# A change to a kernel

A Trainium2 kernel in raw Bass. Each change is traced through the code before it is run; then its result is given, and at the end why.

## The inputs

From the reference program:

~~~python
kernel_name = 'mk_cond_resid_d4_seqx_r4_8db887'
~~~

The reference program's inputs, by name, type and shape:

~~~text
x: float32 [4, 512, 256]
cond_8: float32 [4, 8]
L0_cond_weight: float32 [8, 256, 256]
L0_cond_mask: float32 [256, 256]
L0_cond_bias: float32 [256]
L1_cond_W_up: float32 [8, 512, 256]
L1_cond_b_up: float32 [8, 512]
L1_cond_W_gate: float32 [8, 512, 256]
L1_cond_b_gate: float32 [8, 512]
L1_cond_W_down: float32 [8, 256, 512]
L1_cond_b_down: float32 [8, 256]
L2_cond_skill_gate: float32 [8, 256, 1024]
L2_cond_skill_up: float32 [8, 256, 1024]
L2_cond_skill_down: float32 [8, 1024, 256]
L2_cond_shared_gate: float32 [256, 1024]
L2_cond_shared_up: float32 [256, 1024]
L2_cond_shared_down: float32 [1024, 256]
L3_cond_W_base: float32 [256, 256]
L3_cond_b_base: float32 [256]
L3_cond_As: float32 [8, 16, 256]
L3_cond_Bs: float32 [8, 256, 16]
~~~

## The kernel

This version passes the check below. Parts that the changes do not touch are left out, as marked.

~~~python
from contextlib import ExitStack
import numpy as np
import concourse.bass as bass
from concourse import mybir
F32 = mybir.dt.float32
F32R = mybir.dt.float32r
I32 = mybir.dt.int32
BF16 = mybir.dt.bfloat16
ALU = mybir.AluOpType
ACT = mybir.ActivationFunctionType
AX = mybir.AxisListType
P = 128
B, T, D = 4, 512, 256
E = 8
CB = D // P
H1, H2 = 512, 1024
TILES1, TILES2 = H1 // P, H2 // P
UNITS2 = 3
WT = 3 * D
DOWN0 = 2 * D
W0_PIECES = [(m, first, 2) for m in range(CB) for first in range(0, E, 2)][:-1] + [(1, 6, 1), (1, 7, 1)]
PE_EXPERTS = 5
RAW = 8
SPLIT = 4
AHEAD = 2
RANK = 16
LORA_SCALE = 32.0 / RANK
MOE_SCALE = 1.0 / 12
WARMUP = 16
ROUTE_OFF = -3.0e38
C_COND, C_REP, C_B0, C_B3, C_REV, NCOLS = 0, 32, 36, 38, 40, 64
BU, BG, BD, NB1 = 0, TILES1, 2 * TILES1, 2 * TILES1 + CB
BLOCKS = [(1, 0, 0), (2, 0, 0), (2, 0, 1)]
for row in range(1, B):
    BLOCKS += [(1, row, 0), (2, row - 1, 2), (2, row, 0), (2, row, 1)]
BLOCKS += [(2, B - 1, 2)]
SIZE = [TILES1 if layer == 1 else TILES2 for layer, _, _ in BLOCKS]
FIRST = [sum(SIZE[:k]) for k in range(len(BLOCKS))]
NT = sum(SIZE)
TILES = [(n, k, i, *BLOCKS[k]) for k in range(len(BLOCKS)) for i, n in enumerate(range(FIRST[k], FIRST[k] + SIZE[k]))]
def block_at(layer, row, unit=0):
    return BLOCKS.index((layer, row, unit))
def build(nc, x_d, w0_d, mask_d, w1_d, b1_d, w2_d, base_d, lora_a_d, lora_b_d, out_d):
    ctx = ExitStack()
    with ctx:
        def sb(name, shape, dt=F32):
            return ctx.enter_context(nc.sbuf_tensor(name, shape, dt))
        def psum(name, shape):
            return ctx.enter_context(nc.psum_tensor(name, shape, F32))
        def sem(name):
            return ctx.enter_context(nc.semaphore(name))
        primed = sb("primed", [P, len(BLOCKS) + 1])
        rep_scaled = sb("rep_scaled", [P, B])
        b1 = sb("b1", [P, B, NB1])
        r_eq = sb("r_eq", [P, B, E])
        r_rank = sb("r_rank", [P, B, E])
        r_one = sb("r_one", [P, 2, B, E])
        r_cond2 = sb("r_cond2", [P, B, E])
        r_exp = sb("r_exp", [P, B, E])
        r_prob = sb("r_prob", [P, B, E])
        r_max = sb("r_max", [P, 2, B])
        r_pick = sb("r_pick", [P, 2, B])
        r_sum = sb("r_sum", [P, B])
        r_inv = sb("r_inv", [P, B])
        r_two = sb("r_two", [P, 2, B])
        r_tot = sb("r_tot", [P, B])
        r_w = sb("r_w", [P, B, UNITS2])
        r_w12 = sb("r_w12", [P, B, UNITS2])
        unit_w = sb("unit_w", [P, B, UNITS2])
        expert_f = sb("expert_f", [P, 2, B])
        expert = sb("expert", [P, 2 * B], I32)
        sb("fill", [P, 72])
        x = sb("x", [P, B, CB, T])
        x_hi = sb("x_hi", [P, B * CB * T], F32R)
        x_lo = sb("x_lo", [P, B * CB * T], F32R)
        x0_hi = sb("x0_hi", [P, 2 * CB * T], F32R)
        x0_lo = sb("x0_lo", [P, 2 * CB * T], F32R)
        act = sb("act", [P, 2, T])
        hid = sb("hid", [P, 2, T])
        hid_hi = sb("hid_hi", [P, 2, T], F32R)
        hid_lo = sb("hid_lo", [P, 2, T], F32R)
        raw = sb("raw", [P, RAW, WT])
        w_hi = sb("w_hi", [P, SPLIT, WT], F32R)
        w_lo = sb("w_lo", [P, SPLIT, WT], F32R)
        cols_w0 = sb("cols_w0", [P, NCOLS + CB * E * D])
        mask = sb("mask", [P, CB * D])
        w0_sum = sb("w0_sum", [P, CB * D])
        w0_masked = sb("w0_masked", [P, CB * D])
        w0_hi = sb("w0_hi", [P, CB * D], F32R)
        w0_lo = sb("w0_lo", [P, CB * D], F32R)
        base = sb("base", [P, CB * D])
        w3 = sb("w3", [P, B, CB * D])
        w3_hi = sb("w3_hi", [P, B, CB * D], F32R)
        w3_lo = sb("w3_lo", [P, B, CB * D], F32R)
        diag = sb("diag", [P, E, P])
        lora_bw_hi = sb("lora_bw_hi", [P, B, D], F32R)
        lora_bw_lo = sb("lora_bw_lo", [P, B, D], F32R)
        lora_a = sb("lora_a", [P, D])
        lora_a_hi = sb("lora_a_hi", [P, D], F32R)
        lora_a_lo = sb("lora_a_lo", [P, D], F32R)
        lora_b = sb("lora_b", [P, D])
        zeros = sb("zeros", [P, 2 * P], BF16)
        ident = sb("ident", [P, P])
        act_ps = psum("act_ps", [P, 2, T])
        lin_ps = psum("lin_ps", [P, 2, T])
        acc_ps = psum("acc_ps", [P, CB, T])
        aux_ps = psum("aux_ps", [P, CB, T])
        x0_in = [sem(f"x0_in{c}") for c in range(CB)]
        x_in = [sem(f"x_in{b}") for b in range(B)]
        w0_in = [sem(f"w0_in{q}") for q in range(len(W0_PIECES))]
        mask_in = sem("mask_in")
        b1_in = [sem(f"b1_in{b}") for b in range(B)]
        lora_b_in = sem("lora_b_in")
        lora_a_in = sem("lora_a_in")
        base_in = sem("base_in")
        raw_in = [sem(f"raw_in{s}") for s in range(RAW)]
        out_stored = sem("out_stored")
        route = sem("route")
        route_exp = sem("route_exp")
        expert_ready = sem("expert_ready")
        ident_ready = sem("ident_ready")
        zeros_ready = sem("zeros_ready")
        primed_ready = sem("primed_ready")
        diag_ready = sem("diag_ready")
        w0_row0_done = sem("w0_row0_done")
        w0_step = sem("w0_step")
        w0_part_step = sem("w0_part_step")
        x1_part_added = sem("x1_part_added")
        x1_part_hi = sem("x1_part_hi")
        w0_masked_ready = sem("w0_masked_ready")
        w0_hi_ready = sem("w0_hi_ready")
        w0_lo_ready = sem("w0_lo_ready")
        l0_done = sem("l0_done")
        l0_added = sem("l0_added")
        x_hi_ready = [sem(f"x_hi_ready{layer}") for layer in range(4)]
        x_lo_ready = [sem(f"x_lo_ready{layer}") for layer in range(4)]
        w_hi_ready = sem("w_hi_ready")
        w_hi_c0_ready = sem("w_hi_c0_ready")
        w_lo_ready = sem("w_lo_ready")
        w_lo_c0_ready = [sem(f"w_lo_c0_ready{n}") for n in range(2)]
        act_done = sem("act_done")
        lin_done = sem("lin_done")
        act_ready = sem("act_ready")
        hid_ready = sem("hid_ready")
        hid_hi_ready = sem("hid_hi_ready")
        hid_lo_ready = sem("hid_lo_ready")
        down_done = sem("down_done")
        half_done = sem("half_done")
        unit_added = sem("unit_added")
        rep_scaled_ready = sem("rep_scaled_ready")
        lora_bw_ready = sem("lora_bw_ready")
        lora_bw_hi_ready = sem("lora_bw_hi_ready")
        lora_bw_lo_ready = sem("lora_bw_lo_ready")
        lora_a_hi_ready = sem("lora_a_hi_ready")
        lora_a_lo_ready = sem("lora_a_lo_ready")
        lora_done = sem("lora_done")
        w3_lora_ready = sem("w3_lora_ready")
        w3_ready = sem("w3_ready")
        w3_hi_ready = sem("w3_hi_ready")
        w3_lo_ready = sem("w3_lo_ready")
        l3_done = sem("l3_done")
        l3_added = sem("l3_added")
        x_flat = x[:, :, :, :].rearrange("p b c t -> p (b c t)")
        cols = cols_w0[:, 0:NCOLS]
        w0 = cols_w0[:, NCOLS:NCOLS + CB * E * D].rearrange("p (m e d) -> p m e d", m=CB, e=E)
        def x_part(t, b, c):
            return t[:, (b * CB + c) * T:(b * CB + c + 1) * T]
        def x_row(t, b):
            return t[:, b * CB * T:(b + 1) * CB * T]
        lora_bw = w3[:, :, 0:D]
        def w0_piece(m, g):
            return [q for q, (pm, first, count) in enumerate(W0_PIECES) if pm == m and first <= g < first + count][0]
        def w0_half(t, m):
            return t[:, m * CB * P:(m + 1) * CB * P]
        def cond(b, e):
            return cols[:, C_COND + b * E + e:C_COND + b * E + e + 1]
        def lora_bank(g):
            return [aux_ps[:, 0, :], aux_ps[:, 1, :], act_ps[:, 1, :], lin_ps[:, 1, :]][g]
        def l3_bank(b, m, t):
            if b < B - 1:
                return aux_ps[:, m, :]
            return [act_ps[:, 0, :], lin_ps[:, 0, :] if t == 0 else act_ps[:, 1, :]][m]
        L3_PIECES = [(b, m, 0, T) for b in range(B) for m in range(CB)][:-1] + [
            (B - 1, CB - 1, 0, T // 2), (B - 1, CB - 1, T // 2, T // 2)]
        def load_w0(queue, q):
            m, first, count = W0_PIECES[q]
            a = NCOLS + (m * E + first) * D if q else 0
            z = NCOLS + (m * E + first + count) * D
            queue.dma_start(cols_w0[:, a:z], w0_d[:, a:z]).then_inc(w0_in[q], 16)
        block = ctx.enter_context(nc.Block())
        @block.sync
        def _(sp):
            def load_tile(n, src):
                if n >= RAW:
                    sp.wait_ge(w_hi_ready, n - (RAW - 1))
                    sp.wait_ge(w_lo_ready, n - (RAW - 1))
                sp.dma_start(raw[:, n % RAW, :], src).then_inc(raw_in[n % RAW], 16)
            def store(first, end):
                for q in range(first, end):
                    b, m, t, count = L3_PIECES[q]
                    sp.wait_ge(l3_added, q + 1)
                    sp.dma_start(out_d[b, :, m, t:t + count], x[:, b, m, t:t + count]).then_inc(out_stored, 16)
            load_w0(sp, 0)
            load_w0(sp, 2)
            load_w0(sp, 6)
            sp.dma_start(mask[:, :], mask_d).then_inc(mask_in, 16)
# ... lines 207 to 209 left out
            load_w0(sp, 8)
            sp.wait_ge(expert_ready, 1)
            for n, k, i, layer, b, u in TILES:
                if i == 0 and (layer, b, u) == (2, 0, 1):
                    sp.wait_ge(expert_ready, 2)
                if i == 0 and u < 2:
                    e = sp.value_load(expert[0:1, u * B + b:u * B + b + 1], min_val=0, max_val=E - 1)
# ... lines 217 to 236 left out
        def _(pe):
            def product(out, hi, lo, cols_of, mov_hi, mov_lo, first, last, done=None, before=None):
                n = len(cols_of)
                for q, c in enumerate(cols_of):
                    if before is not None:
                        before(q)
                    pe.matmul(out, hi[:, c:c + P], mov_hi[q], start=first and q == 0, stop=False)
                    pe.matmul(out, hi[:, c:c + P], mov_lo[q], start=False, stop=False)
                    mm = pe.matmul(out, lo[:, c:c + P], mov_hi[q], start=False, stop=last and q == n - 1)
                if done is not None:
                    mm.then_inc(done, 1)
            def x_block(layer, b):
                def wait(c):
                    pe.wait_ge(x_hi_ready[layer], b * CB + c + 1)
                    pe.wait_ge(x_lo_ready[layer], b * CB + c + 1)
                return wait
            def up_block(n, c, xh, xl):
                hi, lo = w_hi[:, n % SPLIT, :], w_lo[:, n % SPLIT, :]
                pe.wait_ge(w_hi_ready, n + 1)
                if c == 0:
                    pe.wait_ge(act_ready, n - 1)
                pe.wait_ge(w_lo_ready, n + 1)
                product(act_ps[:, n % 2, :], hi, lo, [c * P], xh[c:c + 1], xl[c:c + 1], c == 0, c == CB - 1,
                        act_done if c == CB - 1 else None)
                if c == 0:
                    pe.wait_ge(hid_ready, n - 1)
                product(lin_ps[:, n % 2, :], hi, lo, [D + c * P], xh[c:c + 1], xl[c:c + 1], c == 0, c == CB - 1,
                        lin_done if c == CB - 1 else None)
            def first_tiles(c, steps):
                for n, kind in steps:
# ... lines 267 to 287 left out
                    if last:
                        ins.then_inc(lin_done, 1)
            def up(n, xh, xl, before=None):
                hi, lo = w_hi[:, n % SPLIT, :], w_lo[:, n % SPLIT, :]
                pe.wait_ge(w_hi_ready, n + 1)
                pe.wait_ge(w_lo_ready, n + 1)
                pe.wait_ge(act_ready, n - 1)
                if n == TILES1 + 1:
                    pe.wait_ge(w3_lora_ready, 3)
                product(act_ps[:, n % 2, :], hi, lo, [c * P for c in range(CB)], xh, xl, True, True, act_done, before)
                pe.wait_ge(hid_ready, n - 1)
                if n == TILES1 + 1:
                    pe.wait_ge(w3_lora_ready, B)
                product(lin_ps[:, n % 2, :], hi, lo, [D + c * P for c in range(CB)], xh, xl, True, True, lin_done)
            def down(n):
# ... lines 303 to 306 left out
                for m in range(CB):
# ... lines 308 to 311 left out
                    product(acc_ps[:, m, :], hi, lo, [DOWN0 + m * P], [hid_hi[:, n % 2, :]], [hid_lo[:, n % 2, :]],
                            i == 0, i == SIZE[k] - 1,
                            down_done if m == CB - 1 else half_done if split_end else None)
            def x_parts(b, hi=x_hi, lo=x_lo):
                return [x_part(hi, b, c) for c in range(CB)], [x_part(lo, b, c) for c in range(CB)]
            def sum_row0(m, experts, first, last):
                for g in experts:
                    if g == W0_PIECES[w0_piece(m, g)][1]:
                        pe.wait_ge(w0_in[w0_piece(m, g)], 16)
                    pe.wait_ge(diag_ready, g + 1)
                    mm = pe.matmul(acc_ps[:, m, 0:D], diag[:, g, :], w0[:, m, g, :], start=first and g == experts[0],
                                   stop=last and g == experts[-1])
                if last:
                    mm.then_inc(w0_row0_done, 1)
# ... lines 326 to 340 left out
            def layer0(b, m):
                xh, xl = x_parts(b % 2, x0_hi, x0_lo)
                if b == 1:
                    pe.wait_ge(w3_lora_ready, m + 1)
                pe.wait_ge(l0_added, (b - 1) * CB + m + 1)
                if b >= 2:
                    pe.wait_ge(l3_added, (b - 2) * CB + m + 1)
                pe.wait_ge(w0_hi_ready, b * CB + m + 1)
                pe.wait_ge(w0_lo_ready, b * CB + m + 1)
                product(aux_ps[:, m, :], w0_hi[:, :], w0_lo[:, :], [(m * CB + c) * P for c in range(CB)],
                        xh, xl, True, True, l0_done, x_block(0, b) if m == 0 else None)
            def lora(g):
                pair, c = g // 2, g % 2
# ... lines 354 to 367 left out
            def layer3(b, m):
                pe.wait_ge(w3_hi_ready, b + 1)
                pe.wait_ge(w3_lo_ready, b + 1)
                if b < B - 1:
                    pe.wait_ge(l0_added, (b + 2) * CB)
                xh, xl = x_parts(b)
                for _, _, t, count in [piece for piece in L3_PIECES if piece[:2] == (b, m)]:
                    product(l3_bank(b, m, t)[:, t:t + count], w3_hi[:, b, :], w3_lo[:, b, :],
                            [c * D + m * P for c in range(CB)], [v[:, t:t + count] for v in xh],
                            [v[:, t:t + count] for v in xl], True, True, l3_done, x_block(3, b) if m == 0 else None)
            def layer3_block(b, m, c):
                pe.wait_ge(w3_hi_ready, b + 1)
                pe.wait_ge(w3_lo_ready, b + 1)
                pe.wait_ge(l0_added, B * CB)
                x_block(3, b)(c)
                product(l3_bank(b, m, 0), w3_hi[:, b, :], w3_lo[:, b, :], [c * D + m * P], [x_part(x_hi, b, c)],
                        [x_part(x_lo, b, c)], c == 0, c == CB - 1, l3_done if c == CB - 1 else None)
            pe.wait_ge(zeros_ready, 1)
            for _ in range(WARMUP):
                pe.matmul(aux_ps[:, 1, 0:2 * P], zeros[:, 0:P], zeros[:, :], start=True, stop=True)
            sum_row0(0, range(PE_EXPERTS), True, True)
            sum_row0(1, (4, 5, 0, 1, 2, 3), True, False)
            layer0_row0(0, [("hh", 0), ("lh", 0)], True, False)
# ... lines 391 to 395 left out
            for n, k, i, layer, b, u in TILES[2:]:
# ... lines 397 to 402 left out
                else:
                    up(n, *x_parts(b), x_block(layer, b) if i == 0 else None)
                    if n < TILES1:
                        down(n - 2)
# ... lines 407 to 431 left out
        def _(act_e):
            def split_weights(n):
                act_e.wait_ge(raw_in[n % RAW], 16 * (n // RAW + 1))
                if n >= SPLIT:
                    act_e.wait_ge(down_done, n - (SPLIT - 1))
                act_e.activation(w_hi[:, n % SPLIT, :], raw[:, n % RAW, :], ACT.Copy).then_inc(w_hi_ready, 1)
            def split_weights0(part):
                if part == 0:
                    act_e.wait_ge(raw_in[0], 16)
                a, z = part * WT // 2, (part + 1) * WT // 2
                act_e.activation(w_hi[:, 0, a:z], raw[:, 0, a:z],
                                 ACT.Copy).then_inc(w_hi_c0_ready if part == 0 else w_hi_ready, 1)
            def activate(n, func, bias):
                act_e.wait_ge(act_done, n + 1)
                if n >= 2:
                    act_e.wait_ge(hid_ready, n - 1)
                act_e.activation(act[:, n % 2, :], act_ps[:, n % 2, :], func, bias=bias).then_inc(act_ready, 1)
            def split_hidden(n):
                act_e.wait_ge(hid_ready, n + 1)
                if n >= 2:
                    act_e.wait_ge(down_done, n - 1)
                act_e.activation(hid_hi[:, n % 2, :], hid[:, n % 2, :], ACT.Copy).then_inc(hid_hi_ready, 1)
            def split_w0(b, m):
                act_e.wait_ge(w0_masked_ready, b * CB + m + 1)
                if b >= 1:
                    act_e.wait_ge(l0_done, b * CB)
                act_e.activation(w0_half(w0_hi[:, :], m), w0_half(w0_masked[:, :], m), ACT.Copy).then_inc(w0_hi_ready, 1)
            def split_x0(b):
                if b >= 1:
                    act_e.wait_ge(x_in[b], 16)
                if b >= 2:
                    act_e.wait_ge(l0_done, (b - 1) * CB)
                for c in range(CB):
                    if b == 0:
                        act_e.wait_ge(x0_in[c], 16)
                    act_e.activation(x_part(x0_hi, b % 2, c), x_part(x_flat, b, c), ACT.Copy).then_inc(x_hi_ready[0], 1)
            def split_x(layer, b, c):
                if layer == 1:
                    act_e.wait_ge(l0_added, b * CB + c + 1)
                else:
                    act_e.wait_ge(unit_added, (block_at(1, b) if layer == 2 else block_at(2, b, 2)) * CB + c + 1)
                act_e.activation(x_part(x_hi, b, c), x_part(x_flat, b, c), ACT.Copy).then_inc(x_hi_ready[layer], 1)
            def split_x1(half):
                if half == 0:
                    act_e.wait_ge(x1_part_added, 1)
                else:
                    act_e.wait_ge(l0_added, 1)
                act_e.activation(x_part(x_hi, 0, 0)[:, half * T // 2:(half + 1) * T // 2],
                                 x[:, 0, 0, half * T // 2:(half + 1) * T // 2],
                                 ACT.Copy).then_inc(x1_part_hi if half == 0 else x_hi_ready[1], 1)
            def split_lora_bw(pair):
                act_e.wait_ge(lora_bw_ready, 2 * pair + 2)
                act_e.activation(lora_bw_hi[:, 2 * pair:2 * pair + 2, :], lora_bw[:, 2 * pair:2 * pair + 2, :],
                                 ACT.Copy).then_inc(lora_bw_hi_ready, 1)
            def copy_lora(g):
                pair, c = g // 2, g % 2
                act_e.wait_ge(lora_done, g + 1)
                act_e.activation(w3[:, 2 * pair:2 * pair + 2, c * D:(c + 1) * D],
                                 lora_bank(g).rearrange("p (b d) -> p b d", b=2), ACT.Copy).then_inc(w3_lora_ready, 1)
            def split_w3(b):
                act_e.wait_ge(w3_ready, b + 1)
                act_e.activation(w3_hi[:, b, :], w3[:, b, :], ACT.Copy).then_inc(w3_hi_ready, 1)
            def func_of(k):
                return ACT.Silu if BLOCKS[k][0] == 1 else ACT.Gelu_apprx_tanh
            def prime(k):
                act_e.activation(primed[:, k:k + 1], zeros[:, k:k + 1], func_of(k)).then_inc(primed_ready, 1)
            def diagonals():
                act_e.wait_ge(ident_ready, 1)
                act_e.wait_ge(w0_in[0], 16)
                for g in range(E):
                    act_e.activation(diag[:, g, :], ident[:, :], ACT.Copy, scale=cond(0, g)).then_inc(diag_ready, 1)
# ... lines 503 to 507 left out
            act_e.wait_ge(route, 2)
            act_e.activation(r_exp[:, :, :], r_prob[:, :, :], ACT.Exp).then_inc(route_exp, 1)
            prime(0)
            split_w0(0, 0)
            split_x0(0)
            split_w0(0, 1)
            split_weights0(0)
            split_weights0(1)
            split_x1(0)
            split_x1(1)
            split_weights(1)
            split_x(1, 0, 1)
            split_weights(2)
            for n, k, i, layer, b, u in TILES:
                if layer == 1 and i == 0:
                    act_e.wait_ge(b1_in[b], 16)
                activate(n, func_of(k), b1[:, b, BU + i:BU + i + 1] if layer == 1 else 0.0)
                if n == 0:
                    split_weights(n + 3)
                if TILES1 <= n < NT - AHEAD:
                    split_weights(n + AHEAD)
                if k == 1 and i == SIZE[1] - 1:
                    split_w0(1, 0)
                    split_w0(1, 1)
                if k >= 2 and i == 1 and BLOCKS[k - 1][0] == 1:
                    split_x(2, BLOCKS[k - 1][1], 0)
                if k >= 2 and i == 1 and BLOCKS[k - 1][0] == 2 and BLOCKS[k - 1][2] == 2:
                    split_x(3, BLOCKS[k - 1][1], 0)
                if k == 2 and i == 4:
                    split_x(1, 1, 0)
                if (layer, u, i) == (2, 1, 3) and 1 <= b < B - 1:
                    split_x(1, b + 1, 0)
                if (layer, b, u, i) == (2, 0, 2, 7) or (layer, u, i) == (2, 0, 6) and b >= 1:
                    split_w3(b)
                if (layer, u, i) == (2, 2, 4) and b < B - 2:
                    split_w0(b + 2, 0)
                    split_w0(b + 2, 1)
                split_hidden(n)
                if n in (0, 1):
                    split_lora_bw(n)
                if n == 1:
                    act_e.wait_ge(lora_a_in, 16)
                    act_e.activation(lora_a_hi[:, :], lora_a[:, :], ACT.Copy).then_inc(lora_a_hi_ready, 1)
                if n == TILES1 - 2:
                    split_weights(n + AHEAD)
                if n == TILES1 - 1:
                    prime(1)
                    split_weights(n + AHEAD)
                    split_x(2, 0, 0)
                    split_x(2, 0, 1)
                    for g in range(2 * CB):
                        copy_lora(g)
                if k == 1 and i == SIZE[1] - 2:
                    split_x0(1)
                if k >= 2 and i == 1 and BLOCKS[k - 1][0] == 1:
                    split_x(2, BLOCKS[k - 1][1], 1)
                if k >= 2 and i == 1 and BLOCKS[k - 1][0] == 2 and BLOCKS[k - 1][2] == 2:
                    split_x(3, BLOCKS[k - 1][1], 1)
                if k == 2 and i == 4:
                    split_x(1, 1, 1)
                if (layer, u, i) == (2, 1, 3) and 1 <= b < B - 1:
                    split_x(1, b + 1, 1)
                if (layer, u, i) == (2, 2, 3) and b < B - 2:
                    split_x0(b + 2)
                if k >= 1 and i == SIZE[k] - 1 and n + 1 < NT and func_of(k + 1) != func_of(k):
                    prime(k + 1)
            split_x(3, B - 1, 0)
            split_x(3, B - 1, 1)
        @block.vector
        def _(dve):
            step = [0]
            def routed(ins):
                step[0] += 1
                ins.then_inc(route, 1)
                dve.wait_ge(route, step[0])
            c8 = cols[:, C_COND:C_COND + B * E].rearrange("p (b e) -> p b e", b=B)
            rev = cols[:, C_REV:C_REV + E].rearrange("p (a e) -> p a e", a=1).to_broadcast([P, B, E])
            def each(t):
                return t.rearrange("p (b a) -> p b a", a=1).to_broadcast([P, B, E])
            def pick(q, values):
                if q:
                    routed(dve.tensor_reduce(r_max[:, q, :], values, AX.X, ALU.max))
                routed(dve.tensor_tensor(r_eq[:, :, :], values, each(r_max[:, q, :]), ALU.is_ge))
                routed(dve.tensor_tensor(r_rank[:, :, :], r_eq[:, :, :], rev, ALU.mult))
                routed(dve.tensor_reduce(r_pick[:, q, :], r_rank[:, :, :], AX.X, ALU.max))
                routed(dve.tensor_tensor(r_one[:, q, :, :], rev, each(r_pick[:, q, :]), ALU.is_equal))
            def chosen(q):
                routed(dve.tensor_scalar(expert_f[:, q, :], r_pick[:, q, :], -1.0, float(E), ALU.mult, ALU.add))
                dve.tensor_copy(expert[:, q * B:(q + 1) * B], expert_f[:, q, :]).then_inc(expert_ready, 1)
            def routing_first():
                dve.wait_ge(w0_in[0], 16)
                routed(dve.tensor_reduce(r_max[:, 0, :], c8, AX.X, ALU.max))
                routed(dve.tensor_tensor(r_prob[:, :, :], c8, each(r_max[:, 0, :]), ALU.subtract))
                pick(0, c8)
                chosen(0)
            def routing_second():
                routed(dve.scalar_tensor_tensor(out=r_cond2[:, :, :].rearrange("p b e -> p (b e)"),
                                                in0=r_one[:, 0, :, :].rearrange("p b e -> p (b e)"), scalar=ROUTE_OFF,
                                                in1=cols[:, C_COND:C_COND + B * E], op0=ALU.mult, op1=ALU.add))
                pick(1, r_cond2[:, :, :])
                chosen(1)
            def routing_softmax():
                dve.wait_ge(route_exp, 1)
                routed(dve.tensor_reduce(r_sum[:, :], r_exp[:, :, :], AX.X, ALU.add))
                routed(dve.reciprocal(r_inv[:, :], r_sum[:, :]))
                routed(dve.tensor_tensor(r_prob[:, :, :], r_exp[:, :, :], each(r_inv[:, :]), ALU.mult))
                for q in range(2):
                    routed(dve.tensor_tensor(r_rank[:, :, :], r_prob[:, :, :], r_one[:, q, :, :], ALU.mult))
                    routed(dve.tensor_reduce(r_two[:, q, :], r_rank[:, :, :], AX.X, ALU.add))
            def routing_total():
                routed(dve.memset(unit_w[:, :, :], 1.0))
                routed(dve.tensor_tensor(r_tot[:, :], r_two[:, 0, :], r_two[:, 1, :], ALU.add))
                routed(dve.reciprocal(r_inv[:, :], r_tot[:, :]))
            def routing_weight(q):
                routed(dve.tensor_tensor(r_w[:, :, q], r_two[:, q, :], r_inv[:, :], ALU.mult))
                routed(dve.tensor_scalar(r_w12[:, :, q], r_w[:, :, q], MOE_SCALE, None, ALU.mult))
                routed(dve.scalar_tensor_tensor(out=unit_w[:, :, q], in0=r_w[:, :, q], scalar=1.0 - MOE_SCALE,
                                                in1=r_w12[:, :, q], op0=ALU.mult, op1=ALU.add))
            def halves(t):
                return t.rearrange("p (m d) -> p m d", m=CB)
            def sum_w0(b, g):
                if b == 1:
                    if g == 0:
                        dve.wait_ge(w0_masked_ready, CB)
                    for m in range(CB):
                        dve.wait_ge(w0_in[w0_piece(m, g)], 16)
                if g == 0:
                    if b >= 2:
                        dve.wait_ge(w0_masked_ready, b * CB)
                    ins = dve.tensor_scalar(halves(w0_sum[:, :]), w0[:, :, g, :], cond(b, g), None, ALU.mult)
                else:
                    dve.wait_ge(w0_step, (b - 1) * E + g)
                    ins = dve.scalar_tensor_tensor(out=halves(w0_sum[:, :]), in0=w0[:, :, g, :], scalar=cond(b, g),
                                                   in1=halves(w0_sum[:, :]), op0=ALU.mult, op1=ALU.add)
                ins.then_inc(w0_step, 1)
            def part_row0():
                part = w0_half(w0_sum[:, :], 0)
                for q, g in enumerate(range(PE_EXPERTS, E)):
                    dve.wait_ge(w0_in[w0_piece(0, g)], 16)
                    if q == 0:
                        ins = dve.tensor_scalar(part, w0[:, 0, g, :], cond(0, g), None, ALU.mult)
                    else:
                        dve.wait_ge(w0_part_step, q)
                        ins = dve.scalar_tensor_tensor(out=part, in0=w0[:, 0, g, :], scalar=cond(0, g), in1=part,
                                                       op0=ALU.mult, op1=ALU.add)
                    ins.then_inc(w0_part_step, 1)
                dve.wait_ge(w0_part_step, E - PE_EXPERTS)
                dve.wait_ge(w0_row0_done, 1)
                dve.tensor_tensor(part, acc_ps[:, 0, 0:D], part, ALU.add).then_inc(w0_part_step, 1)
            def mask_row0(m):
                if m == 0:
                    dve.wait_ge(mask_in, 16)
                    dve.wait_ge(w0_part_step, E - PE_EXPERTS + 1)
                    total = w0_half(w0_sum[:, :], 0)
                else:
                    dve.wait_ge(w0_row0_done, m + 1)
                    total = acc_ps[:, m, 0:D]
                dve.tensor_tensor(w0_half(w0_masked[:, :], m), total, w0_half(mask[:, :], m),
                                  ALU.mult).then_inc(w0_masked_ready, 1)
            def mask_w0(b):
                dve.wait_ge(w0_step, b * E)
                for m in range(CB):
                    dve.tensor_tensor(w0_half(w0_masked[:, :], m), w0_half(w0_sum[:, :], m), w0_half(mask[:, :], m),
                                      ALU.mult).then_inc(w0_masked_ready, 1)
            def split_w0(b, m):
                dve.wait_ge(w0_hi_ready, b * CB + m + 1)
                dve.tensor_tensor(w0_half(w0_lo[:, :], m), w0_half(w0_masked[:, :], m),
                                  w0_half(w0_hi[:, :].bitcast(F32), m), ALU.subtract).then_inc(w0_lo_ready, 1)
            def split_x0(b, c):
                dve.wait_ge(x_hi_ready[0], b * CB + c + 1)
                dve.tensor_tensor(x_part(x0_lo, b % 2, c), x_part(x_flat, b, c),
                                  x_part(x0_hi, b % 2, c).bitcast(F32), ALU.subtract).then_inc(x_lo_ready[0], 1)
            def split_x(layer, b, c):
                dve.wait_ge(x_hi_ready[layer], b * CB + c + 1)
                dve.tensor_tensor(x_part(x_lo, b, c), x_part(x_flat, b, c), x_part(x_hi, b, c).bitcast(F32),
                                  ALU.subtract).then_inc(x_lo_ready[layer], 1)
            def split_weights(n, part, parts=2):
                a, z = part * WT // parts, (part + 1) * WT // parts
                dve.wait_ge(w_hi_ready, n + 1)
                ins = dve.tensor_tensor(w_lo[:, n % SPLIT, a:z], raw[:, n % RAW, a:z],
                                        w_hi[:, n % SPLIT, a:z].bitcast(F32), ALU.subtract)
                if part == parts - 1:
                    ins.then_inc(w_lo_ready, 1)
                elif n == 1:
                    ins.then_inc(w_lo_c0_ready[1], 1)
            def hidden(n, bias):
                dve.wait_ge(act_ready, n + 1)
                dve.wait_ge(lin_done, n + 1)
                if bias is None:
                    ins = dve.tensor_tensor(hid[:, n % 2, :], lin_ps[:, n % 2, :], act[:, n % 2, :], ALU.mult)
                else:
                    ins = dve.scalar_tensor_tensor(out=hid[:, n % 2, :], in0=lin_ps[:, n % 2, :], scalar=bias,
                                                   in1=act[:, n % 2, :], op0=ALU.add, op1=ALU.mult)
                ins.then_inc(hid_ready, 1)
            def split_hidden(n):
                dve.wait_ge(hid_hi_ready, n + 1)
                dve.tensor_tensor(hid_lo[:, n % 2, :], hid[:, n % 2, :], hid_hi[:, n % 2, :].bitcast(F32),
                                  ALU.subtract).then_inc(hid_lo_ready, 1)
            def add_l0(b, m):
                dve.wait_ge(l0_done, b * CB + m + 1)
                dve.scalar_tensor_tensor(out=x[:, b, m, :], in0=aux_ps[:, m, :],
                                         scalar=cols[:, C_B0 + m:C_B0 + m + 1], in1=x[:, b, m, :],
                                         op0=ALU.add, op1=ALU.add).then_inc(l0_added, 1)
            def add_x1(half):
                if half == 0:
                    dve.wait_ge(l0_done, 1)
                t, z = half * T // 2, (half + 1) * T // 2
                dve.scalar_tensor_tensor(out=x[:, 0, 0, t:z], in0=aux_ps[:, 0, t:z], scalar=cols[:, C_B0:C_B0 + 1],
                                         in1=x[:, 0, 0, t:z], op0=ALU.add,
                                         op1=ALU.add).then_inc(x1_part_added if half == 0 else l0_added, 1)
            def split_x1(half):
                dve.wait_ge(x1_part_hi if half == 0 else x_hi_ready[1], 1)
                t, z = half * T // 2, (half + 1) * T // 2
                ins = dve.tensor_tensor(x_part(x_lo, 0, 0)[:, t:z], x[:, 0, 0, t:z],
                                        x_part(x_hi, 0, 0)[:, t:z].bitcast(F32), ALU.subtract)
                if half == 1:
                    ins.then_inc(x_lo_ready[1], 1)
            def add_block(k):
# ... lines 726 to 735 left out
                elif k < len(BLOCKS) - 1:
                    dve.scalar_tensor_tensor(out=x_row(x_flat, b), in0=acc_ps[:, :, :].rearrange("p c t -> p (c t)"),
                                             scalar=unit_w[:, b, u:u + 1], in1=x_row(x_flat, b),
                                             op0=ALU.mult, op1=ALU.add).then_inc(unit_added, CB)
                else:
                    for c in range(CB):
                        dve.wait_ge(*((half_done, 2) if c == 0 else (down_done, NT)))
                        dve.scalar_tensor_tensor(out=x[:, b, c, :], in0=acc_ps[:, c, :], scalar=unit_w[:, b, u:u + 1],
                                                 in1=x[:, b, c, :], op0=ALU.mult, op1=ALU.add).then_inc(unit_added, 1)
            def add_base(b):
                if b == 0:
                    dve.wait_ge(base_in, 16)
                dve.wait_ge(w3_lora_ready, b + 1)
                dve.tensor_tensor(w3[:, b, :], w3[:, b, :], base[:, :], ALU.add).then_inc(w3_ready, 1)
            def split_w3(b):
                dve.wait_ge(w3_hi_ready, b + 1)
                dve.tensor_tensor(w3_lo[:, b, :], w3[:, b, :], w3_hi[:, b, :].bitcast(F32),
                                  ALU.subtract).then_inc(w3_lo_ready, 1)
            def add_l3(first, end):
                for q in range(first, end):
                    b, m, t, count = L3_PIECES[q]
                    dve.wait_ge(l3_done, q + 1)
                    dve.scalar_tensor_tensor(out=x[:, b, m, t:t + count], in0=l3_bank(b, m, t)[:, t:t + count],
                                             scalar=cols[:, C_B3 + m:C_B3 + m + 1], in1=x[:, b, m, t:t + count],
                                             op0=ALU.add, op1=ALU.add).then_inc(l3_added, 1)
            def between(n, k, i, layer, b, u):
                def both(f, *args):
                    for c in range(CB):
                        f(*args, c)
                if n == TILES1 - 1:
                    add_block(0)
                    both(split_x, 2, 0)
                    split_weights(n + AHEAD, 0, 1)
                if k == 1:
                    if i == 0:
                        routing_second()
                    if i == 1:
                        routing_softmax()
                    if i == 2:
                        for g in range(3):
                            sum_w0(1, g)
                    if i == 3:
                        sum_w0(1, 3)
                        sum_w0(1, 4)
                    if i == 4:
                        sum_w0(1, 5)
                        routing_total()
                    if i == 5:
                        sum_w0(1, 6)
                        routing_weight(0)
                    if i == 6:
                        sum_w0(1, 7)
                        mask_w0(1)
                    if i == 7:
                        both(split_w0, 1)
                        routing_weight(1)
                if k == 2:
                    if i == 1:
                        both(split_x0, 1)
                    if i == 3:
                        both(add_l0, 1)
                    if i == 5:
                        both(split_x, 1, 1)
                    if i in (2, 4, 6, 7):
                        sum_w0(2, (2, 4, 6, 7).index(i))
                if k == 3 and i >= 1:
                    sum_w0(2, 3 + i)
                if k == 4 and i == 2:
                    sum_w0(2, 7)
                if k >= 2 and i == 1 and BLOCKS[k - 1][0] == 1:
                    both(split_x, 2, BLOCKS[k - 1][1])
                if k >= 2 and i == 1 and BLOCKS[k - 1][0] == 2 and BLOCKS[k - 1][2] == 2:
                    both(split_x, 3, BLOCKS[k - 1][1])
                if (layer, b, u) == (2, 1, 0) and i in (2, 4, 7):
                    sum_w0(3, (2, 4, 7).index(i))
                if (layer, b, u) == (2, 1, 1) and i in (0, 1, 3, 5, 6):
                    sum_w0(3, 3 + (0, 1, 3, 5, 6).index(i))
                if (layer, u, i) == (2, 2, 3) and b < B - 2:
                    mask_w0(b + 2)
                if (layer, u, i) == (2, 2, 4) and b < B - 2:
                    both(split_w0, b + 2)
                if (layer, u, i) == (2, 2, 5) and b < B - 2:
                    both(split_x0, b + 2)
                if (layer, u, i) == (2, 1, 2) and 1 <= b < B - 1:
                    both(add_l0, b + 1)
                if (layer, u, i) == (2, 1, 4) and 1 <= b < B - 1:
                    both(split_x, 1, b + 1)
                if (layer, u, i) == (2, 0, 3) and 1 <= b < B - 1:
                    add_l3((b - 1) * CB, b * CB)
                if (layer, b, u, i) == (2, 0, 2, 6) or (layer, u, i) == (2, 0, 5) and b >= 1:
                    add_base(b)
                if (layer, b, u, i) == (2, 0, 2, 7) or (layer, u, i) == (2, 0, 6) and b >= 1:
                    split_w3(b)
            dve.memset(zeros[:, :], 0.0).then_inc(zeros_ready, 1)
            routing_first()
            dve.tensor_scalar(rep_scaled[:, :], cols[:, C_REP:C_REP + B], LORA_SCALE, None,
                              ALU.mult).then_inc(rep_scaled_ready, 1)
            part_row0()
            mask_row0(0)
            split_w0(0, 0)
            split_x0(0, 0)
            split_x0(0, 1)
            mask_row0(1)
            split_w0(0, 1)
            add_x1(0)
            add_x1(1)
            split_x1(0)
            split_x1(1)
            add_l0(0, 1)
            split_weights(1, 0)
            split_x(1, 0, 1)
            dve.wait_ge(w_lo_c0_ready[0], 2)
            split_weights(0, 1)
            split_weights(1, 1)
            split_weights(2, 0, 1)
            for n, k, i, layer, b, u in TILES:
                if layer == 1 and i == 0:
                    dve.wait_ge(b1_in[b], 16)
                hidden(n, b1[:, b, BG + i:BG + i + 1] if layer == 1 else None)
                ahead = n + 3 if n == 0 else n + AHEAD
                if (n == 0 or n >= TILES1) and ahead < NT:
                    split_weights(ahead, 0)
                if i == 0 and k >= 2:
                    add_block(k - 1)
                split_hidden(n)
                if (n == 0 or n >= TILES1) and ahead < NT:
                    split_weights(ahead, 1)
                if n == TILES1 - 2:
                    split_weights(ahead, 0, 1)
                between(n, k, i, layer, b, u)
            add_block(len(BLOCKS) - 1)
            for c in range(CB):
                split_x(3, B - 1, c)
            add_l3((B - 2) * CB, len(L3_PIECES))
        @block.gpsimd
        def _(pool):
            pool.wait_ge(zeros_ready, 1)
            pool.affine_select(out=ident[:, :], in_=zeros[:, 0:P], pattern=[[1, P]], compare_op=ALU.not_equal, fill=1.0,
                               base=0, channel_multiplier=-1).then_inc(ident_ready, 1)
            pool.wait_ge(w_hi_c0_ready, 1)
            for a, z in ((0, D), (D, D + P)):
                pool.tensor_tensor(w_lo[:, 0, a:z], raw[:, 0, a:z], w_hi[:, 0, a:z].bitcast(F32),
                                   ALU.subtract).then_inc(w_lo_c0_ready[0], 1)
            pool.wait_ge(rep_scaled_ready, 1)
            pool.wait_ge(lora_b_in, 16)
            for b in range(B):
                pool.tensor_scalar(lora_bw[:, b, :], lora_b[:, :], rep_scaled[:, b:b + 1], None,
                                   ALU.mult).then_inc(lora_bw_ready, 1)
            for b in range(B):
                pool.wait_ge(lora_bw_ready, b + 1)
                pool.wait_ge(lora_bw_hi_ready, b // 2 + 1)
                pool.tensor_tensor(lora_bw_lo[:, b, :], lora_bw[:, b, :], lora_bw_hi[:, b, :].bitcast(F32),
                                   ALU.subtract).then_inc(lora_bw_lo_ready, 1)
            pool.wait_ge(lora_a_hi_ready, 1)
            pool.tensor_tensor(lora_a_lo[:, :], lora_a[:, :], lora_a_hi[:, :].bitcast(F32),
                               ALU.subtract).then_inc(lora_a_lo_ready, 1)
def kernel(x, cond_8, L0_cond_weight, L0_cond_mask, L0_cond_bias, L1_cond_W_up, L1_cond_b_up, L1_cond_W_gate,
           L1_cond_b_gate, L1_cond_W_down, L1_cond_b_down, L2_cond_skill_gate, L2_cond_skill_up, L2_cond_skill_down,
           L2_cond_shared_gate, L2_cond_shared_up, L2_cond_shared_down, L3_cond_W_base, L3_cond_b_base, L3_cond_As,
           L3_cond_Bs):
    import concourse.bacc as bacc
    from concourse.bass_utils import run_bass_kernel_spmd
    def arr(a):
        return np.asarray(a)
    def in_blocks(a):
        a = np.swapaxes(arr(a), -1, -2)
        a = a.reshape(*a.shape[:-2], CB, P, a.shape[-1])
        return np.swapaxes(a, -3, -2)
    def tiles(a, lin, down):
        n, _, h = a.shape
        both = [w.reshape(n, CB, P, h // P, P).transpose(0, 3, 2, 1, 4).reshape(n, h // P, P, D) for w in (a, lin)]
        return np.concatenate([*both, down.reshape(n, h // P, P, D)], axis=-1)
    def by_half(a):
        a = a.reshape(*a.shape[:-1], CB, P)
        return np.swapaxes(a, -3, -2).reshape(*a.shape[:-3], CB * D)
    def swap(a):
        return np.swapaxes(arr(a), -1, -2)
    def with_shared(skill, shared):
        return np.concatenate([arr(skill), arr(shared)[None]], axis=0)
    cond = arr(cond_8)
    cols = np.zeros((P, NCOLS), np.float32)
    cols[:, C_COND:C_COND + B * E] = cond.reshape(1, B * E)
    cols[:, C_REP:C_REP + B] = np.repeat(cond.T, RANK, axis=0)
    cols[:, C_B0:C_B0 + CB] = arr(L0_cond_bias).reshape(CB, P).T
    cols[:, C_B3:C_B3 + CB] = arr(L3_cond_b_base).reshape(CB, P).T
    cols[:, C_REV:C_REV + E] = np.arange(E, 0, -1, dtype=np.float32)
    b1 = np.concatenate([arr(L1_cond_b_up).reshape(E, TILES1, P), arr(L1_cond_b_gate).reshape(E, TILES1, P),
                         arr(L1_cond_b_down).reshape(E, CB, P)], axis=1).transpose(0, 2, 1)
    arrays = {
        "x_in": arr(x).reshape(B, T, CB, P).transpose(0, 3, 2, 1),
        "w0_in": np.concatenate([cols, by_half(in_blocks(L0_cond_weight)).reshape(E, P, CB, D).transpose(
            1, 2, 0, 3).reshape(P, CB * E * D)], axis=1),
        "mask_in": by_half(in_blocks(L0_cond_mask)),
        "w1_in": tiles(swap(L1_cond_W_up), swap(L1_cond_W_gate), swap(L1_cond_W_down)),
        "b1_in": b1,
        "w2_in": tiles(with_shared(L2_cond_skill_gate, L2_cond_shared_gate),
                       with_shared(L2_cond_skill_up, L2_cond_shared_up),
                       with_shared(L2_cond_skill_down, L2_cond_shared_down)),
        "base_in": in_blocks(L3_cond_W_base).reshape(P, CB * D),
        "lora_a_in": arr(L3_cond_As).reshape(E * RANK, D),
        "lora_b_in": swap(L3_cond_Bs).reshape(E * RANK, D),
    }
    arrays = {name: np.ascontiguousarray(a) for name, a in arrays.items()}
    nc = bacc.Bacc("TRN2", target_bir_lowering=False, num_devices=1)
    args = [nc.dram_tensor(name, a.shape, F32, kind="ExternalInput").ap() for name, a in arrays.items()]
    out = nc.dram_tensor("out", (B, P, CB, T), F32, kind="ExternalOutput").ap()
    build(nc, *args, out)
    r = run_bass_kernel_spmd(nc, [arrays], core_ids=[0])
    return r.results[0]["out"].transpose(0, 3, 2, 1).reshape(B, T, D)
~~~

## The check

Each version is built for the chip and then run in the instruction-level simulator with its race detector on. The run must end, and the outputs must be finite and agree with the reference within bounds. A version can fail by a data race, a semaphore race, a deadlock, NaN or inf, wrong values, a read of memory that it has not written, or a refusal by the build. The simulator fills memory that was never written with NaN and refuses most reads of bytes that still belong to an earlier tile.

## Change 1, to the kernel above

~~~diff
--- before.py
+++ after.py
@@ -19,7 +19,7 @@
 WT = 3 * D
 DOWN0 = 2 * D
 W0_PIECES = [(m, first, 2) for m in range(CB) for first in range(0, E, 2)][:-1] + [(1, 6, 1), (1, 7, 1)]
-PE_EXPERTS = 5
+PE_EXPERTS = 4
 RAW = 8
 SPLIT = 4
 AHEAD = 2
@@ -118,6 +118,7 @@
         route = sem("route")
         route_exp = sem("route_exp")
         expert_ready = sem("expert_ready")
+        r_one0_ready = sem("r_one0_ready")
         ident_ready = sem("ident_ready")
         zeros_ready = sem("zeros_ready")
         primed_ready = sem("primed_ready")
@@ -590,6 +591,7 @@
                 routed(dve.tensor_tensor(r_eq[:, :, :], values, each(r_max[:, q, :]), ALU.is_ge))
                 routed(dve.tensor_tensor(r_rank[:, :, :], r_eq[:, :, :], rev, ALU.mult))
                 routed(dve.tensor_reduce(r_pick[:, q, :], r_rank[:, :, :], AX.X, ALU.max))
+            def one_of(q):
                 routed(dve.tensor_tensor(r_one[:, q, :, :], rev, each(r_pick[:, q, :]), ALU.is_equal))
             def chosen(q):
                 routed(dve.tensor_scalar(expert_f[:, q, :], r_pick[:, q, :], -1.0, float(E), ALU.mult, ALU.add))
@@ -601,10 +603,12 @@
                 pick(0, c8)
                 chosen(0)
             def routing_second():
+                dve.wait_ge(r_one0_ready, 1)
                 routed(dve.scalar_tensor_tensor(out=r_cond2[:, :, :].rearrange("p b e -> p (b e)"),
                                                 in0=r_one[:, 0, :, :].rearrange("p b e -> p (b e)"), scalar=ROUTE_OFF,
                                                 in1=cols[:, C_COND:C_COND + B * E], op0=ALU.mult, op1=ALU.add))
                 pick(1, r_cond2[:, :, :])
+                one_of(1)
                 chosen(1)
             def routing_softmax():
                 dve.wait_ge(route_exp, 1)
@@ -828,8 +832,6 @@
                     split_w3(b)
             dve.memset(zeros[:, :], 0.0).then_inc(zeros_ready, 1)
             routing_first()
-            dve.tensor_scalar(rep_scaled[:, :], cols[:, C_REP:C_REP + B], LORA_SCALE, None,
-                              ALU.mult).then_inc(rep_scaled_ready, 1)
             part_row0()
             mask_row0(0)
             split_w0(0, 0)
@@ -872,6 +874,14 @@
             pool.wait_ge(zeros_ready, 1)
             pool.affine_select(out=ident[:, :], in_=zeros[:, 0:P], pattern=[[1, P]], compare_op=ALU.not_equal, fill=1.0,
                                base=0, channel_multiplier=-1).then_inc(ident_ready, 1)
+            pool.wait_ge(w0_in[0], 16)
+            pool.tensor_scalar(rep_scaled[:, :], cols[:, C_REP:C_REP + B], LORA_SCALE, None,
+                               ALU.mult).then_inc(rep_scaled_ready, 1)
+            pool.wait_ge(expert_ready, 1)
+            pool.tensor_tensor(r_one[:, 0, :, :],
+                               cols[:, C_REV:C_REV + E].rearrange("p (a e) -> p a e", a=1).to_broadcast([P, B, E]),
+                               r_pick[:, 0, :].rearrange("p (b a) -> p b a", a=1).to_broadcast([P, B, E]),
+                               ALU.is_equal).then_inc(r_one0_ready, 1)
             pool.wait_ge(w_hi_c0_ready, 1)
             for a, z in ((0, D), (D, D + P)):
                 pool.tensor_tensor(w_lo[:, 0, a:z], raw[:, 0, a:z], w_hi[:, 0, a:z].bitcast(F32),
~~~

### Trace

1. The hunks in order.
 - `PE_EXPERTS` goes from 5 to 4. It feeds `sum_row0(0, range(PE_EXPERTS), ...)`, the loop of `part_row0`, and the `w0_part_step` counts in `part_row0` and `mask_row0`. It touches `acc_ps` bank m=0, `w0_sum`, `w0_in`.
 - A new semaphore `r_one0_ready`.
 - `pick` loses its write of `r_one[:, q]`, which becomes `one_of(q)`.
 - `routing_second` gains `dve.wait_ge(r_one0_ready, 1)` and a call of `one_of(1)`. `routing_first` calls no `one_of`.
 - DVE loses the write of `rep_scaled` after `routing_first`.
 - Pool gains three things after the identity: a wait on `w0_in[0]` with the `rep_scaled` write, then a wait on `expert_ready`, then the `is_equal` into `r_one[:, 0]`.

2. `PE_EXPERTS` on the PE side. The loop is g = 0, 1, 2, 3. `W0_PIECES` for m=0 is piece 0 (experts 0, 1), 1 (2, 3), 2 (4, 5), 3 (6, 7). The wait is issued when `g == W0_PIECES[w0_piece(m, g)][1]`, so g=0 waits for `w0_in[0]` and g=2 for `w0_in[1]`; g=1 and g=3 lie in pieces already waited for. `start` is at g=0, `stop` at g=3, and `mm.then_inc(w0_row0_done, 1)` sits on the g=3 matmul. Does the PE now read an m=0 expert whose wait was lost with g=4? Piece 2 of m=0 is not read by this sum any more. The m=1 sum `(4, 5, 0, 1, 2, 3)` uses its own pieces: g=4 waits for piece 6, g=0 for 4, g=2 for 5. Closed by those waits.

3. `part_row0` on DVE. Now g = 4, 5, 6, 7 with q = 0..3. At q=0, g=4 waits for `w0_in[2]`, which `load_w0(sp, 2)` raises to 16. q=1 waits for `w0_part_step` 1, q=2 for 2, q=3 for 3. Four increments are made; `dve.wait_ge(w0_part_step, E - PE_EXPERTS)` waits for 4. The add of `acc_ps[:, 0, 0:D]` makes it 5, and `mask_row0(0)` waits for `E - PE_EXPERTS + 1` = 5. All eight experts are summed once: 0..3 on PE, 4..7 on DVE. The scalar `cond(0, g)` comes from piece 0, waited for in `routing_first`. Only the order of fp32 additions shifts, so the value stays within rounding.

4. The bank of that sum. DVE reads `acc_ps[:, 0]` after `w0_row0_done` is 1, while the PE may be on `acc_ps[:, 1]`. Each row of `acc_ps` is 512 fp32, 2 KiB, one bank; the Trainium skill's PSUM page makes collisions a matter of bank and quadrant, so different banks are clean. Expert 4's diagonal is still produced by `for g in range(E)` and still used by m=1, so `diag_ready` counts do not move. The inside of `layer0_row0` is left out and is not judged.

5. The semaphore. The printed list comes to well below a hundred names, against 256 in hardware. `r_one0_ready` has one increment (Pool) and one wait (DVE, value 1), so no second increment can meet the wait.

6. The `route` counter. `routed` increments and waits for `step[0]`, a Python counter, so it renumbers itself. In `routing_first`: reduce 1, subtract 2, eq 3, rank 4, `r_pick` 5, `expert_f` 6 (was 7). The other printed waiter is `act_e.wait_ge(route, 2)` before Exp over `r_prob`; step 2 is still the subtract into `r_prob`. The renumbering therefore starts after that value and leaves ACT's wait correct.

7. Does Pool read `r_pick[:, 0]` before it is written? `pick(0, c8)` writes it as step 5 and DVE waits for `route` 5. `chosen(0)` then writes `expert_f` and waits for 6, and only afterwards issues `dve.tensor_copy(expert[...]).then_inc(expert_ready, 1)`. So `expert_ready` at 1 follows the completed `r_pick[:, 0]` write. The second increment, in `chosen(1)`, comes from the same DVE much later, and the wait is satisfied by the first; DVE cannot even reach it before Pool raises `r_one0_ready`. Closed by `pool.wait_ge(expert_ready, 1)`.

8. The other Pool operands. `cols` holds C_REP at 32..35 and C_REV at 40..47. `load_w0` with q=0 starts at a=0, so piece 0 brings all NCOLS columns; `pool.wait_ge(w0_in[0], 16)` precedes both readers, and 16 is the full count for one DMA. Both Pool instructions read and write SBUF only, fp32, from partition 0. The `is_equal` operands are [P, 4, 8] with zero steps in the free dimensions, partition step in dim 0, and out `r_one[:, 0, :, :]` is [P, 4, 8]. The `rep_scaled` scale is an immediate. The skill's GPSIMD page bars PSUM operands and names no bar on a comparison; it does not list the accepted ALU operations either, so a small doubt about `is_equal` on Pool remains.

9. Does a Pool instruction race with its own predecessor? `rep_scaled` is read as a scalar by the `lora_bw` loop after `pool.wait_ge(rep_scaled_ready, 1)`, a completion wait. `r_one[:, 0]` reads nothing that Pool wrote. The neighbouring `affine_select` writes `ident`, disjoint from both. No overlap.

10. Readers of `r_one[:, 0]`. The first is the `scalar_tensor_tensor` of `routing_second`, at k=1, i=0, right behind `dve.wait_ge(r_one0_ready, 1)`. The second is `routing_softmax` with q=0, at i=1, later in the same DVE stream. `one_of(1)` writes `r_one[:, 1]`, 128 bytes further on, and sits before `chosen(1)` after `r_pick[:, 1]` is waited for by `routed`. Are Pool's inputs overwritten while it reads? `pick(1)` rewrites `r_eq` and `r_rank`, which Pool does not touch, and `r_pick[:, 1]`, other bytes; it also follows Pool's completion. Closed.

11. The removed DVE `rep_scaled`. Its increment moves to Pool, still one. Its printed reader is Pool alone. The neighbours on DVE become the `expert` copy and `part_row0`'s write of `w0_sum`, which share no bytes.

12. Deadlock. Pool's order is `zeros_ready`, `w0_in[0]`, `expert_ready` 1, then `w_hi_c0_ready`. The first is DVE's opening memset, the second a DMA, the third the end of `routing_first`, which waits only for `w0_in[0]` and its own `route`. ACT's diagonals need `ident_ready`, raised before the new waits. ACT's `split_weights0(0)` waits on `raw_in[0]`, whose load needs `expert_ready` 1, independent of Pool's new work. DVE's `w_lo_c0_ready[0]` wait of 2 comes after `routing_first`. At k=1 DVE needs `r_one0_ready`, already behind Pool's pieces that DVE has waited for. No cycle closes.

13. Weighing. No printed line leaves a write unordered or a count short. The riskiest new access is Pool's read of `r_pick[:, 0, :]`, closed by `pool.wait_ge(expert_ready, 1)`, with the return closed by `dve.wait_ge(r_one0_ready, 1)`. The remaining doubt is the build's view of `is_equal` on Pool. The forecast is that the version passes.

Verdict before the run: it passes the check (chance of passing: 90 in 100).

### Result

The version was refused by the build.

~~~text
AssertionError: tensor_tensor on nc.gpsimd: is_equal with in0 dt.float32, in1 dt.float32 and out dt.float32 has no Pool-engine datapath: with a floating-point out the Pool engine runs only pow, or add, subtract and mult on floating-point inputs (neuron-cc: NCC_IBIR766 "the Pool engine only supports pow/add/subtract/mult for float TensorTensor", or NCC_IXCG966 / NCC_IXCG083 when in0 is a 32- or 64-bit integer); use nc.vector.tensor_tensor
  line 952, in kernel: build(nc, *args, out)
  line 872, in build: @block.gpsimd
  line 881, in _: pool.tensor_tensor(r_one[:, 0, :, :],
~~~

## Trying a fix

The build refuses the `pool.tensor_tensor` that writes `r_one[:, 0, :, :]`: `is_equal` with float32 inputs and a float32 output has no Pool datapath there. Such an output allows only pow, or add, subtract and mult on floating-point inputs. The change set this off by moving the comparison from `pick` on DVE to Pool. Step 8 of the trace left it only as a small doubt. The repair can form `r_one[:, 0]` on an engine that has this `tensor_tensor` comparison, before `routing_second` reads it. `one_of(0)` does this on DVE, and the second pick already uses that form. Called at the head of `routing_second`, it stays out of `routing_first`, so the opening of DVE remains lighter. `r_one0_ready` and Pool's wait on `expert_ready` then have no purpose. The other printed Pool `tensor_tensor` calls use subtract, so none needs mending.

~~~diff
--- before.py
+++ after.py
@@ -119,5 +119,4 @@
         route_exp = sem("route_exp")
         expert_ready = sem("expert_ready")
-        r_one0_ready = sem("r_one0_ready")
         ident_ready = sem("ident_ready")
         zeros_ready = sem("zeros_ready")
@@ -604,5 +603,5 @@
                 chosen(0)
             def routing_second():
-                dve.wait_ge(r_one0_ready, 1)
+                one_of(0)
                 routed(dve.scalar_tensor_tensor(out=r_cond2[:, :, :].rearrange("p b e -> p (b e)"),
                                                 in0=r_one[:, 0, :, :].rearrange("p b e -> p (b e)"), scalar=ROUTE_OFF,
@@ -878,9 +877,4 @@
             pool.tensor_scalar(rep_scaled[:, :], cols[:, C_REP:C_REP + B], LORA_SCALE, None,
                                ALU.mult).then_inc(rep_scaled_ready, 1)
-            pool.wait_ge(expert_ready, 1)
-            pool.tensor_tensor(r_one[:, 0, :, :],
-                               cols[:, C_REV:C_REV + E].rearrange("p (a e) -> p a e", a=1).to_broadcast([P, B, E]),
-                               r_pick[:, 0, :].rearrange("p (b a) -> p b a", a=1).to_broadcast([P, B, E]),
-                               ALU.is_equal).then_inc(r_one0_ready, 1)
             pool.wait_ge(w_hi_c0_ready, 1)
             for a, z in ((0, D), (D, D + P)):
~~~

DVE already ran this comparison in the passing kernel. `r_pick[:, 0]` is complete by route step 5, and `routed` makes DVE wait for the new `r_one[:, 0]` before the `scalar_tensor_tensor` reads it. The step numbers follow the Python counter, and ACT still waits for step 2. What remains is a fault that the refusal hid, in the change to `PE_EXPERTS` or in Pool's `rep_scaled`; their printed waits and counts agree, so a pass is likely. Chance of passing: 93 in 100.

The patched version passed the check.

The run confirms that the build accepts the version without the Pool comparison and that the kernel passes; it was not run on a chip. The patch cures the fault. It gives up one part of the change: Pool no longer forms `r_one[:, 0]`; DVE does so at the head of `routing_second`. The five-to-four change of `PE_EXPERTS` and Pool's `rep_scaled` passed together; no run tested either alone. The printed code shows no other place to mend.

## Why change 1 failed

The rule comes from the build: on Pool, a `tensor_tensor` is accepted only for certain pairs of ALU operation and dtypes, and a floating-point comparison is not among them. `r_one`, `r_pick` and `cols_w0` take the default `F32` of `sb`. The assertion fires while the instruction is being built, before any semaphore or ordering matters. Before the change, the comparison stood in `pick` as a `dve.tensor_tensor`, on an engine for which the build accepts it.

On a chip. The build refuses this version, so no program exists and nothing reaches a chip.

The trace in hindsight. Step 8 went wrong. It checked memory, partitions and shapes of the Pool comparison, but took the absence of a bar that it could find as near-permission. Step 13 named the doubt again, yet the forecast gave it little weight.

The printed Pool code gave a hint but no proof: the other `pool.tensor_tensor` calls use `ALU.subtract`, and the `pool.tensor_scalar` calls use `ALU.mult`. `ALU.is_equal` was the one operation of a Pool `tensor_tensor` with no precedent in the kernel.

Recounting steps 3 and 6 gives the same numbers: `w0_part_step` reaches 4 and then 5, and `expert_f` is route step 6 instead of 7.

To carry over. When a change moves a `tensor_tensor` from the Vector engine to Pool, check the ALU operation together with its dtypes, not only the memory and ordering: by this message, a floating-point output on Pool allows only pow, or add, subtract and mult on floating-point inputs.
